# A change to a kernel

A Trainium2 kernel in raw Bass. Each change is traced through the code before it is run; then its result is given, and at the end why.

## The inputs

The reference program's inputs, by name, type and shape:

~~~text
L0_attn_x: float32 [1, 2048, 128]
L0_attn_W_in: float32 [128, 288]
L0_attn_w_conv: float32 [4, 1, 288]
L0_attn_b_conv: float32 [288]
L0_attn_theta: float32 [1, 1, 32, 4, 4]
L0_attn_decay_slopes: float32 [28]
L0_attn_anchor_slopes: float32 [4]
L0_attn_score_scale: float32 [32]
L0_attn_deriv_logits: float32 [3]
L0_attn_norm_scale: float32 [32]
L0_attn_W_re: float32 [16, 4]
L0_attn_W_im: float32 [16, 4]
L0_attn_W_out: float32 [128, 128]
L0_ffn_router_w: float32 [64, 128]
L0_ffn_correction_bias: float32 [64]
L0_ffn_up_w: float32 [64, 128, 64]
L0_ffn_down_w: float32 [64, 64, 128]
L0_ffn_shared_up_w: float32 [128, 256]
L0_ffn_shared_down_w: float32 [256, 128]
L0_c: float32 [1, 128]
L0_wmod: float32 [128, 768]
L1_attn_Wqa: float32 [128, 64]
L1_attn_Wqb: float32 [64, 128]
L1_attn_Wkva: float32 [128, 32]
L1_attn_Wkvb: float32 [32, 64]
L1_attn_Wout: float32 [128, 128]
L1_attn_bout: float32 [128]
L1_ffn_w_router: float32 [128, 8]
L1_ffn_w_gating: float32 [128, 8]
L1_ffn_w_gate: float32 [8, 128, 512]
L1_ffn_w_up: float32 [8, 128, 512]
L1_ffn_w_down: float32 [8, 512, 128]
L1_c: float32 [1, 128]
L1_wmod: float32 [128, 768]
~~~

## The kernel

This version passes the check below. Parts that the changes do not touch are left out, as marked.

~~~python
from contextlib import ExitStack
import concourse.bass as bass
from concourse import mybir
F32 = mybir.dt.float32
BF16 = mybir.dt.bfloat16
F32R = mybir.dt.float32r
ALU = mybir.AluOpType
ACT = mybir.ActivationFunctionType
AX_X = mybir.AxisListType.X
P = 128
T = 2048
D = 128
NT = T // P
CW = 512
NC = T // CW
TPC = CW // P
# ... lines 17 to 22 left out
NLOAD = NPAIR // GP
# ... lines 24 to 28 left out
H1, G1, HD = 16, 4, 8
QL, KVL = 64, 32
HPG = H1 // G1
PRODUCTS = ((0, 0), (0, 1), (1, 0), (1, 1), (0, 2), (2, 0))
# ... lines 33 to 38 stand in the diff
NITEM = len(ITEMS)
LAST_OF = {c: n for n, (c, g) in enumerate(ITEMS)}
E1, F1 = 8, 512
FT = F1 // P
# ... lines 43 to 48 left out
def attention_schedule():
    steps = [(n, j) for n, (c, _) in enumerate(ITEMS) for j in range(TPC * (c + 1))]
    first = {}
    for k, (n, _) in enumerate(steps):
        first.setdefault(n, k)
    stacks, needed = [], []
    for c, g in ITEMS:
# ... lines 56 to 60 left out
    for n, (c, _) in enumerate(ITEMS):
# ... lines 62 to 66 left out
        for k, (what, t, u) in enumerate(blocks):
# ... lines 68 to 76 left out
    for n, (c, _) in enumerate(ITEMS):
# ... lines 78 to 94 left out
def adaln_two_layers(nc, A, out):
    ctx = ExitStack()
    with ctx:
        def sb(name, shape, dt=F32):
            return ctx.enter_context(nc.sbuf_tensor(name, shape, dt))
        def sem(name):
            return ctx.enter_context(nc.semaphore(name))
# ... lines 102 to 104 left out
        hT = sb("hT", [P, PAD + T])
        wslot = sb("wslot", [P, 2, 1536])
        ident = sb("ident", [P, P])
        identb = sb("identb", [P, P], BF16)
# ... lines 109 to 123 left out
        wkvb = sb("wkvb", [KVL, G1 * HD * 2])
        wkk = sb("wkk", [KVL, 3, G1 * HD])
# ... lines 126 to 128 left out
        wkv = sb("wkv", [P, 3, G1 * HD])
# ... lines 130 to 142 left out
        ps = ctx.enter_context(nc.psum_tensor("ps", [P, 8, CW], F32))
# ... lines 144 to 171 left out
        tw = take([T])
        pw = take([T])
# ... lines 174 to 203 left out
        scT = take([T])
        yT = take([T])
        sq0 = take([NBUF, CW])
        prod0 = take([NBUF, CW])
        VTAIL = AW - NT * G1 * 32
        ETAIL = VTAIL - G1 * 3 * NPART * P // 2
        assert at[0] <= ETAIL, at[0]
        at[0] = ETAIL
        spread = take([G1, 3, NPART, P], BF16)
        vaug = take([NT, G1, 32])
        at[0] = 0
        qst = take([NC, G1, 2, CW], BF16)
        kst = take([2, G1, T], BF16)
# ... lines 217 to 222 left out
        ropec = take([T])
        ropes = take([T])
# ... lines 225 to 236 left out
        hs1 = take([2, T], F32R)
        hcw = take([2, 2, T], F32R)
# ... lines 239 to 241 left out
        cwT = take([T])
        cwb = take([2, T])
# ... lines 244 to 250 left out
        y1T = take([T])
        obuf = take([NT, D])
        sc_dram = nc.dram_tensor("root_weights", [E0, T], F32).ap()
        q_dram = nc.dram_tensor("q_parts", [NC, H1, HD, NPART, CW], BF16).ap()
        k_dram = nc.dram_tensor("k_parts", [G1 * HD, NPART, T], BF16).ap()
        cw_dram = nc.dram_tensor("expert_weights", [E1, T], F32).ap()
# ... lines 257 to 262 left out
        ld_c = sem("ld_c")
# ... lines 264 to 268 left out
        ld_nm = [sem(f"ld_nm{g}") for g in range(G1)]
# ... lines 270 to 309 left out
        yg_ready = sem("yg_ready")
# ... lines 311 to 328 left out
        moe_prod = sem("moe_prod")
# ... lines 330 to 333 left out
        hs_lo = [sem(f"hs{l}_lo") for l in range(2)]
        moe_down = sem("moe_down")
        y0_ready = sem("y0_ready")
        y0_tr = sem("y0_tr")
# ... lines 338 to 343 stand in the diff
        ld_k1 = sem("ld_k1")
# ... lines 345 to 350 stand in the diff
        wm_ready = sem("wm_ready")
        bias_ready = sem("bias_ready")
        wo1_ready = sem("wo1_ready")
        q_mm = sem("q_mm")
# ... lines 355 to 362 left out
        split_ready = sem("split_ready")
# ... lines 364 to 393 left out
        STEPS, SLOTS, LAST_SLOTS, STACKS, NEEDED = attention_schedule()
        NFIRST = len(SLOTS[0])
        PRE = NEEDED[0]
        def slot_bank(m):
            return m % 2 if m < NFIRST else (0, 1, 7)[m % 3]
        ORDER = [x for part in SLOTS for x in part] + LAST_SLOTS
        READ = {}
# ... lines 401 to 403 left out
            same = [k for k in range(m) if slot_bank(k) == slot_bank(m)]
            return ORDER[same[-1]] if same else None
        assert [x[2:] for x in ORDER if x[0] == "stack"] == STACKS[PRE:]
        ROPE_AT = (5, 9)
# ... lines 408 to 421 stand in the diff
                masked += 2
                MASKED[s] = masked
        BIAS_AT = 2 * TPC * next(n for n, (c, _) in enumerate(ITEMS) if c > 0)
        HALF = GP * NC
        MU = 2 * GP * NC
        assert MU == 2 * FT * NC
        N_IT0 = NLOAD // 2
        N_IT1 = E1 // 2
        def up0(slot, part, pair):
            return wsp0[:, slot, part, pair * P:(pair + 1) * P]
        def down0(slot, part, pair):
            return wsp0[:, slot, part, GP * P + pair * P:GP * P + (pair + 1) * P]
        def w1(slot, part, which, ft):
            return wsp1[:, slot, part, which * F1 + ft * P:which * F1 + (ft + 1) * P]
        def piece(n):
            return slice(n * CW, (n + 1) * CW)
        def tiles(c):
            return range(TPC * c, TPC * c + TPC)
        def chunk(c):
            return slice(c * CW, (c + 1) * CW)
        col = {n: i for i, n in enumerate(
# ... lines 443 to 458 left out
        def _(sp):
            sp.dma_start(tc("c0"), A["L0_c"].rearrange("a (p b) -> (a p) b", b=1)).then_inc(ld_mod, 16)
            sp.dma_start(tc("c1"), A["L1_c"].rearrange("a (p b) -> (a p) b", b=1)).then_inc(ld_mod, 16)
            sp.dma_start(wmod[:, 0, :], A["L0_wmod"]).then_inc(ld_mod, 16)
            sp.dma_start(wmod[:, 1, :], A["L1_wmod"]).then_inc(ld_mod, 16)
            x_v = A["L0_attn_x"].rearrange("a (n p) d -> p (a n) d", p=P)
# ... lines 465 to 467 left out
            sp.dma_start(ident[:, :], A["ident"]).then_inc(ld_const, 16)
            sp.dma_start(blk[:, :], A["blk"]).then_inc(ld_const, 16)
            sp.dma_start(win, A["L0_attn_W_in"]).then_inc(ld_a, 16)
            sp.dma_start(wcv, A["L0_attn_w_conv"].rearrange("k a c -> a (k c)").broadcast_to(
                [P, TAPS * (2 * D + K0)]).rearrange("p (k c) -> p k c", k=TAPS))\
              .then_inc(ld_a, 16)
            sp.dma_start(tw, A["dist"]).then_inc(ld_a, 16)
            bc = A["L0_attn_b_conv"]
            sp.dma_start(tc("bval"), bc[0:D].rearrange("(p b) -> p b", b=1)).then_inc(ld_small, 16)
            sp.dma_start(tc("bgate"), bc[D:2 * D].rearrange("(p b) -> p b", b=1)).then_inc(ld_small, 16)
            def by_head(dst, lo, n, src):
                sp.dma_start(dst[H0 * lo:H0 * (lo + n), :],
                             src.rearrange("(k h b) -> k h b", h=1, b=1).broadcast_to([n, H0, 1]))\
                  .then_inc(ld_small, 16)
            by_head(tc("bs"), 0, K0, bc[2 * D:2 * D + K0])
            by_head(tc("ss"), 0, K0, A["L0_attn_score_scale"])
            na = A["L0_attn_anchor_slopes"].shape[0]
            by_head(tc("slope"), 0, K0 - na, A["L0_attn_decay_slopes"])
            by_head(tc("slope"), K0 - na, na, A["L0_attn_anchor_slopes"])
            sp.dma_start(theta_c, A["L0_attn_theta"].rearrange("a b k h m -> (a b k h) m")).then_inc(ld_small, 16)
            sp.dma_start(dlog, A["L0_attn_deriv_logits"].rearrange("(a n) -> a n", a=1).broadcast_to([P, 3]))\
              .then_inc(ld_small, 16)
            for i, name in enumerate(("L0_attn_W_re", "L0_attn_W_im")):
                w = A[name].rearrange("(h m) j -> h (m j)", m=M0)
                sp.dma_start(wrows[:, i].rearrange("p m j -> p (m j)"),
                             w.unsqueeze(0).broadcast_to([K0, H0, M0 * H0])).then_inc(ld_small, 16)
            for i in range(2):
                n_v = A["L0_attn_norm_scale"].rearrange("(i h m) -> i h m", i=2, m=M0)[i]
                sp.dma_start(nscale[:, i, :],
                             n_v.unsqueeze(0).broadcast_to([K0, H0, M0])).then_inc(ld_small, 16)
            sp.dma_start(wo0[:, :], A["L0_attn_W_out"]).then_inc(ld_b, 16)
            sp.dma_start(rwn[:, :], A["L0_ffn_router_w"]).then_inc(ld_b, 16)
            sp.dma_start(cbias[:, :], A["L0_ffn_correction_bias"].rearrange("(a n) -> a n", a=1).broadcast_to([P, E0]))\
              .then_inc(ld_b, 16)
            up_v = A["L0_ffn_up_w"].rearrange("e d f -> d e f")
            down_v = A["L0_ffn_down_w"].rearrange("(n two) f d -> (two f) n d", two=2)
# ... lines 504 to 510 left out
            for dst, name in ((wqa[:, :], "L1_attn_Wqa"), (wkva[:, :], "L1_attn_Wkva"),
                              (wqb[:, 0, :], "L1_attn_Wqb"), (wkvb[:, :], "L1_attn_Wkvb"),
                              (wo1[:, :], "L1_attn_Wout"), (wr1[:, 0:E1], "L1_ffn_w_router"),
                              (wr1[:, E1:2 * E1], "L1_ffn_w_gating"), (identb[:, :], "identb"),
                              (maskqk[:, :], "maskqk"), (maskkq[:, :], "maskkq")):
                sp.dma_start(dst, A[name]).then_inc(ld_c, 16)
            sp.dma_start(bo1[:, :], A["L1_attn_bout"].rearrange("(a n) -> a n", a=1).broadcast_to([P, D]))\
              .then_inc(ld_c, 16)
            sp.dma_start(onerow[:, :], A["onerow"]).then_inc(ld_c, 16)
            sp.wait_ge(x1_ready, NC)
            sp.dma_start(wsh[:, 0, :], A["L0_ffn_shared_up_w"]).then_inc(ld_sel, 16)
            sp.dma_start(wsh[:, 1, :].rearrange("p (n d) -> p n d", d=D),
                         A["L0_ffn_shared_down_w"].rearrange("(n p) d -> p n d", p=P)).then_inc(ld_sel, 16)
            sp.dma_start(spread, A["spread"].rearrange("p (g k a m) -> p g k a m", g=G1, k=3, a=NPART))\
# ... lines 525 to 528 left out
            def load_cb(buf, pair):
                for e in range(2):
                    sp.dma_start(cbw[e * I0:(e + 1) * I0, buf, :],
                                 sc_dram[bass.ds(2 * pair + e, 1), :].broadcast_to([I0, T])).then_inc(ld_cb[buf], 16)
# ... lines 533 to 536 left out
            for pair in range(NCBUF, 2 * GP):
                sp.wait_ge(moe_prod, NC * (pair - NCBUF + 1))
                load_cb(pair % NCBUF, pair)
            def refill(it, last):
                for slot in range(2):
# ... lines 542 to 544 left out
                    for k in range(GP):
                        pair = slot * GP + k
                        sp.wait_ge(moe_prod, it * MU + NC * (pair - NCBUF + 1))
                        load_cb(pair % NCBUF, it * (2 * GP) + pair)
            with sp.Fori(1, N_IT0 - 1) as it:
                refill(it, False)
            refill(N_IT0 - 1, True)
            w1_views = [A["L1_ffn_w_gate"], A["L1_ffn_w_up"],
                        A["L1_ffn_w_down"].rearrange("e (n p) d -> e p n d", p=P)]
            def load1(slot, e):
                for which in range(2):
                    sp.dma_start(wslot[:, slot, which * F1:(which + 1) * F1],
                                 w1_views[which][bass.ds(e, 1), :, :].rearrange("a p n -> (a p) n"))\
                      .then_inc(ld_w1[slot], 16)
                sp.dma_start(wslot[:, slot, 2 * F1:3 * F1].rearrange("p (n d) -> p n d", d=D),
                             w1_views[2][bass.ds(e, 1), :, :, :].rearrange("a p n d -> (a p) n d"))\
                  .then_inc(ld_w1[slot], 16)
            sp.wait_ge(moe_down, N_IT0 * MU)
# ... lines 563 to 571 stand in the diff
                for half in range(2):
                    r = half * STRIP + KROWS
                    sp.dma_start(kst[r:r + 2, half, :, CW:T], A["ones"].rearrange("(a b) n -> a b n", a=1)
                                 .broadcast_to([2, G1, T - CW])).then_inc(ld_ones, 16)
                sp.wait_ge(st_k, 16 * (NC - 1))
            def stack_k(part, done):
                for half in range(2):
                    for y, (_, x) in enumerate(PRODUCTS):
                        r = half * STRIP + y * HD
                        sp.dma_start(kst[r:r + HD, half, :, part],
                                     k_dram[:, x, part].rearrange("(g e) t -> e g t", e=HD)).then_inc(done, 16)
            def stack_q(c):
                sp.wait_ge(split_ready, c + 1)
                sp.dma_start(q_dram[c].rearrange("h e a t -> (h e) a t"), q3[:, c]).then_inc(st_q[c], 16)
                sp.wait_ge(st_q[c], 16)
                for half in range(2):
                    heads = q_dram[c].rearrange("(m s) e a t -> s e m a t", s=2)[half]
                    for y, (x, _) in enumerate(PRODUCTS):
                        r = half * STRIP + y * HD
                        sp.dma_start(qst[r:r + HD, c].rearrange("p g a t -> p (g a) t"), heads[:, :, x, :])\
                          .then_inc(ld_q[c], 16)
            def maxima_rows(n):
                c, g = ITEMS[n]
                sp.wait_ge(slot_read, READ["maxima", n])
                for s in range(2):
                    sp.dma_start(qst[KROWS + s:P:STRIP, c, g].rearrange("p a t -> p (a t)"),
                                 nrow[s * HPG * TPC:(s + 1) * HPG * TPC, n % 2, :]).then_inc(ld_nm[n % G1], 16)
# ... lines 599 to 601 left out
            stack_q(1)
            maxima_rows(1)
            stack_k(slice(2 * CW, T), ld_k23)
            for n in range(2, NITEM):
# ... lines 606 to 611 stand in the diff
            def load_cwb(slot, e):
                sp.dma_start(cwb[:, slot, :], cw_dram[bass.ds(e, 1), :].broadcast_to([P, T]))\
                  .then_inc(ld_cwb[slot], 16)
            load_cwb(1, 1)
            with sp.Fori(1, N_IT1) as it:
                for slot in range(2):
                    sp.wait_ge(w1_lo, it * 6 + (3 * slot - 3))
                    load1(slot, it * 2 + slot)
# ... lines 620 to 628 left out
        def _(pool):
# ... lines 630 to 649 left out
                pool.wait_ge(moe_sq, n0 + (k + 1))
                pool.wait_ge(moe_hi, n0 + (k + 1))
                g.tensor_tensor(hid0[:, k % NBUF, 1, :], sq0[:, k % NBUF, :],
                                hid0[:, k % NBUF, 0, :].bitcast(F32), ALU.subtract).then_inc(moe_lo, 1)
# ... lines 654 to 659 stand in the diff
                    continue
                for pair in range(2):
                    pool.wait_ge(p2_exp, 2 * s + pair + 1)
                    corner = probs[:, s % 2, 2 * pair:2 * pair + 2, off:off + P]
                    g.affine_select(corner, corner, [[0, 2], [1, P]], ALU.is_ge, 0.0, 0, -1).then_inc(p2_mask, 1)
                if MASKED[s] == BIAS_AT:
                    pool.wait_ge(wo1_ready, 1)
                    g.tensor_tensor(xt[:, :, :], xt[:, :, :], bo1[:, :].unsqueeze(1).broadcast_to([P, NT, D]), ALU.add)\
                        .then_inc(bias_ready, 1)
# ... lines 669 to 677 stand in the diff
                    if c == 0 and i == 0:
                        pe.wait_ge(ld_const, 32)
                    if c >= 2:
                        pe.wait_ge(ln_h, i * NC + c - 1)
                    for k, t in enumerate(tiles(c)):
                        last = nc.tensor.transpose(ps[:, c % 2, k * P:(k + 1) * P], xn[:, t, :], ident[:, :])
                    last.then_inc(ln_tr, 1)
                    after(c)
            pe.wait_ge(ld_mod, 64)
            pe.wait_ge(scb_ready, 2)
            for l in range(2):
                mm(ps[:, 2, l * P:(l + 1) * P], scb[:, l, :], wmod[:, l, 2 * D:3 * D], start=True, stop=True)
                for n, j in enumerate((0, 1, 3, 4, 5)):
                    last = mm(ps[:, 3, 8 * l + n:8 * l + n + 1], wmod[:, l, j * D:(j + 1) * D],
                              tc("sc0" if l == 0 else "sc1"), start=True, stop=True)
            last.then_inc(mod_mm, 1)
            norm(0)
            def project(bank, grp, c, done):
                for k in range(TAPS):
                    last = mm(ps[:, bank, :], wfold[:, k, grp, :], hT[:, c * CW + k:c * CW + k + CW],
# ... lines 698 to 718 left out
            def mix(c):
                if c == 0:
                    pe.wait_ge(bd_ready, 1)
                if c >= 2:
                    pe.wait_ge(yg_ready, c - 1)
                for n in range(2 * M0):
                    pe.wait_ge(num_ready, 2 * M0 * c + n + 1)
                    last = mm(ps[:, 6 + c % 2, :], bd[:, n // M0, n % M0].rearrange("p k j -> p (k j)"),
                              nums[:, c % 2, n, :], start=(n == 0), stop=(n == 2 * M0 - 1))
                last.then_inc(y_mm, 1)
                for n in range(2 * M0):
                    if n % M0 == 0:
                        pe.wait_ge(sq_ready, 2 * c + n // M0 + 1)
                    last = mm(ps[:, c % 2, :], blk[:, :], sqs[:, n, :], start=(n == 0), stop=(n == 2 * M0 - 1))
                last.then_inc(ss_mm, 1)
            def out0(c):
                pe.wait_ge(yg_ready, c + 1)
# ... lines 736 to 740 left out
                for k, t in enumerate(tiles(c)):
                    last = mm(ps[:, 2 + c % 2, k * P:(k + 1) * P], yg[:, t * P:(t + 1) * P], wo0[:, :],
# ... lines 743 to 745 left out
            nc.tensor.transpose(ps[:, 7, 0:E0], rwn[:, :], ident[0:E0, 0:E0]).then_inc(rw_tr, 1)
# ... lines 747 to 757 left out
            def route0(c):
                pe.wait_ge(ln_h, 1 * NC + c + 1)
                for t in tiles(c):
# ... lines 761 to 767 stand in the diff
            pe.wait_ge(ld_sel, 32)
            def shared_up(n):
                if n >= 2:
                    pe.wait_ge(sh_hid, n - 1)
                mm(ps[:, n % 2, :], wsh[:, 0, (n // NC) * P:(n // NC + 1) * P], rhs(n % NC),
                   start=True, stop=True).then_inc(sh_up, 1)
            def shared_down(n):
# ... lines 775 to 777 left out
                mm(ps[:, 4 + n % NC, :], wsh[:, 1, (n // NC) * P:(n // NC + 1) * P], hid[:, n % 2, :],
# ... lines 779 to 786 left out
            nc.tensor.transpose(ps[0:QL, 2, 0:P], wqa[:, :], ident[:, :])
            nc.tensor.transpose(ps[0:KVL, 3, 0:P], wkva[:, :], ident[:, :]).then_inc(wt_tr, 1)
            pe.wait_ge(wt_ready, 2)
            pe.wait_ge(wk_ready, 6)
            mm(ps[:, 2, 0:2 * D], wqaT[:, :], wqb.rearrange("p a d -> p (a d)"), start=True, stop=True)
# ... lines 792 to 797 stand in the diff
                    last = nc.tensor.transpose(ps[0:E0, c, k * P:(k + 1) * P], b1[:, t, :], ident[:, :])
                last.then_inc(comb_tr, 1)
            for k in range(NPE * NC):
                pair, c = k // NC, k % NC
# ... lines 802 to 805 left out
                for e in range(2):
                    last = mm(ps[e * I0:(e + 1) * I0, c, :],
                              ident[0:E0, 2 * pair + e:2 * pair + e + 1].broadcast_to([E0, I0]),
                              scT[0:E0, chunk(c)], start=True, stop=True, tile_position=(0, e * I0))
                last.then_inc(spread_mm, 1)
            def three(bank, w, x, start, stop):
                mm(bank, w(0), x(0), start=start, stop=False)
                mm(bank, w(0), x(1), start=False, stop=False)
                return mm(bank, w(1), x(0), start=False, stop=stop)
            def look0(k, n0, loads):
# ... lines 816 to 819 left out
                if n0 is None:
                    pe.wait_ge(spread_T, NPE * NC - NC + k + 1)
                else:
                    pe.wait_ge(moe_prod, n0 + (k - 3))
# ... lines 824 to 841 left out
            with pe.Fori(1, N_IT0 - 1) as it:
# ... lines 843 to 848 left out
            for k in range(MU):
                if k + LOOK < MU:
                    look0(k + LOOK, (N_IT0 - 1) * MU, N_IT0 * 4)
                sum0((N_IT0 - 1) * MU, k, k >= MU - NC)
            for c in range(NC):
# ... lines 854 to 856 left out
                for k in range(TPC):
                    last = nc.tensor.transpose(ps[:, 2 + c % 2, k * P:(k + 1) * P],
                                               yT[:, c * CW + k * P:c * CW + (k + 1) * P], ident[:, :])
                last.then_inc(y0_tr, 1)
                if c == 1:
                    pe.wait_ge(y0_ready, NC)
                    spare(6, 7)
                if c == NC - 1:
                    spare(8, 7)
            def queries(c):
# ... lines 867 to 874 left out
                mm(ps[:, b, :], wq[:, 0, :], rhs(c), start=True, stop=True)
                mm(ps[:, b + 1, :], wq[:, 1, :], rhs(c), start=True, stop=True).then_inc(q_mm, 1)
            def keys():
                pe.wait_ge(y0_ready, NC)
                for kind in range(2):
                    for c in range(NC):
                        pe.wait_ge(ln_h, 2 * NC + c + 1)
                        last = mm(ps[32 * c:32 * c + 32, 6 + kind, :], wkv[:, kind, :], rhs(c), start=True, stop=True,
                                  tile_position=(0, 32 * c))
                last.then_inc(k_mm, 1)
            def values_all():
                for t in range(NT):
                    last = mm(ps[:, 6, t * 32:(t + 1) * 32], hT[:, PAD + t * P:PAD + (t + 1) * P], wkv[:, 2, :],
                              start=True, stop=True)
                last.then_inc(v_mm, 1)
            def after_turn(c):
                if c == 0:
                    spare(6, 7)
                elif c < NC - 1:
                    queries(c - 1)
                else:
                    spare(6, 7)
            def stack(e, b):
                c, g, kind = STACKS[e]
                r = slice(0, P) if kind else slice(32 * c, 32 * c + 32)
                for a in range(NPART):
                    last = mm(b, spread[r, g, kind, a, :], (q3[:, c, a, :] if kind else k3[r, a, :]),
                              start=(a == 0), stop=(a == NPART - 1))
                return last
            def stacks_before():
                pe.wait_ge(ld_e, 16)
                for e in range(PRE):
                    if STACKS[e][2]:
                        pe.wait_ge(split_ready, 1)
                    else:
                        pe.wait_ge(stack_ready, 1)
                        spare(6, 0)
# ... lines 912 to 914 left out
            def slot(what):
# ... lines 916 to 923 left out
                if what[0] == "stack":
                    e = PRE + READ[what] - 1
                    pe.wait_ge(split_ready, STACKS[e][0] + 1)
                    stack(e, b).then_inc(stack_mm, 1)
                    return
                if what[0] in ("scores", "diag", "below3", "below12"):
                    _, n, t, u, i = what
                    c, g = ITEMS[n]
                    pe.wait_ge(stack_ready, NEEDED[n])
                    if c > 0:
                        pe.wait_ge(ld_ones, 16 * 2)
                        pe.wait_ge(ld_k1, 16 * 2 * len(PRODUCTS))
                        if c > 1:
                            pe.wait_ge(ld_k23, 16 * 2 * len(PRODUCTS))
# ... lines 938 to 946 stand in the diff
                    if what[0] == "scores":
                        last = pairs(0, t, u * CW, CW)
                    elif what[0] == "below3":
# ... lines 950 to 953 left out
                    else:
                        for k in range(TPC):
                            pairs(k * P, TPC * c + k, c * CW + k * P, P, stop=False)
                        last = mm(b, identb[:, :], maskqk[:, :].unsqueeze(1).broadcast_to([P, TPC, P]),
                                  start=False, stop=True, skip_group_check=True)
                elif what[0] == "maxima":
                    pe.wait_ge(nm_ready, what[1] + 1)
                    last = nc.tensor.transpose(b[0:2 * HPG * TPC, 0:P // 2].bitcast(BF16),
                                               nm2.rearrange("p s n -> p (s n)"), identb[:, :])
                elif what[0] == "out":
                    n = what[1]
                    pe.wait_ge(o_copy, n + 1)
                    for k in range(TPC):
                        last = nc.tensor.transpose(b[:, k * P:(k + 1) * P], oT[:, n % 2, k * P:(k + 1) * P],
                                                   ident[:, :])
                elif what[0] == "turned":
                    c = what[1]
                    pe.wait_ge(slot_read, READ["out", LAST_OF[c]])
                    for k, t in enumerate(tiles(c)):
                        last = nc.tensor.transpose(b[:, k * P:(k + 1) * P], otok[:, t, :], ident[:, :])
                else:
                    c = what[1]
                    pe.wait_ge(slot_read, READ["turned", c])
                    for k in range(TPC):
                        last = mm(b[:, k * P:(k + 1) * P], oTT[:, c % 2, k * P:(k + 1) * P], wo1[:, :],
                                  start=True, stop=True)
                last.then_inc(slot_mm, 1)
            def sum_scores(s, pair):
                n, j = STEPS[s]
                c, g = ITEMS[n]
# ... lines 984 to 986 left out
                for i in range(2):
                    r = slice(STRIP * i, STRIP * i + MROWS)
                    last = mm(ps[:, 2 + 2 * pair + i, off:CW], kst[r, i, g, j * P:(j + 1) * P],
                              qst[r, c, g, pair, off:CW], start=True, stop=True)
                last.then_inc(p2_mm, 1)
            def values(s):
                n, j = STEPS[s]
                c, g = ITEMS[n]
# ... lines 995 to 1002 left out
                for i in range(HPG):
                    last = mm(ps[32 * i:32 * i + 32, 6, off:CW], vaug[:, j, g, :],
# ... lines 1005 to 1007 left out
            norm(2, after_turn)
            keys()
            queries(2)
            spare(8, 0)
            stacks_before()
            for what in SLOTS[0]:
# ... lines 1014 to 1017 left out
            for s, (n, j) in enumerate(STEPS):
                beside = SLOTS[s + 1]
                if j == 0:
                    pe.wait_ge(ld_nm[n % G1], 32 * (n // G1 + 1))
# ... lines 1022 to 1032 left out
            values(len(STEPS) - 1)
            for what in LAST_SLOTS:
                slot(what)
            def route1(c):
                pe.wait_ge(ln_h, 3 * NC + c + 1)
                for t in tiles(c):
# ... lines 1039 to 1046 stand in the diff
                    last = mm(ps[:, 4 + c, k * P:(k + 1) * P], cw[:, t, 0:1].broadcast_to([P, P]), ident[:, :],
                              is_transpose=True, start=True, stop=True)
                last.then_inc(cw_tr, 1)
            for t in range(NT):
                last = nc.tensor.transpose(ps[0:E1, t // TPC, t % TPC * P:(t % TPC + 1) * P], cw[:, t, :],
                                           ident[:, :])
            last.then_inc(cw_tr, 1)
            pe.wait_ge(cwT_ready, 1)
            def look1(k, n0, w_parts, h_parts):
# ... lines 1056 to 1059 left out
                if n0 is not None:
# ... lines 1061 to 1090 left out
            for c in range(NC):
# ... lines 1092 to 1094 left out
                for k in range(TPC):
                    last = nc.tensor.transpose(ps[:, 2 + c % 2, k * P:(k + 1) * P],
                                               y1T[:, c * CW + k * P:c * CW + (k + 1) * P], ident[:, :])
                last.then_inc(y1_tr, 1)
        @block.scalar
        def _(act):
# ... lines 1101 to 1107 left out
            def norm(i, after=lambda c: None):
                l, j = i // 2, 2 * (i % 2)
                if i == 0:
                    act.wait_ge(mod_ready, 1)
                for c in range(NC + 1):
                    if c < NC:
                        act.wait_ge(ln_var, i * NC + c + 1)
                        a(sd[:, TPC * c:TPC * c + TPC], mv[:, TPC * c:TPC * c + TPC, 1], ACT.Sqrt).then_inc(ln_sd, 1)
                    if c >= 1:
                        b = c - 1
                        act.wait_ge(ln_tr, i * NC + b + 1)
                        if i % 2:
                            a((hs0, hs1)[l][:, 0, chunk(b)], ps[:, b % 2, :], ACT.Identity,
                              bias=modc[:, l, j:j + 1], scale=modc[:, l, j + 1:j + 2])
                        a(hT[:, PAD + b * CW:PAD + (b + 1) * CW], ps[:, b % 2, :], ACT.Identity,
                          bias=modc[:, l, j:j + 1], scale=modc[:, l, j + 1:j + 2]).then_inc(ln_h, 1)
                        after(b)
            act.wait_ge(ld_mod, 64)
            a(tiny[:, 2:4], tiny[:, 0:2], ACT.Silu).then_inc(silu_c, 1)
            norm(0)
# ... lines 1128 to 1206 left out
            a(wkv.rearrange("p a d -> p (a d)"), ps[:, 3, 0:3 * G1 * HD], ACT.Copy).then_inc(wm_ready, 1)
# ... lines 1208 to 1213 left out
            def square_unit(n0, k):
                act.wait_ge(moe_prod, n0 + (k + 1))
                a(sq0[:, k % NBUF, :], prod0[:, k % NBUF, :], ACT.Square).then_inc(moe_sq, 1)
                a(hid0[:, k % NBUF, 0, :], prod0[:, k % NBUF, :], ACT.Square).then_inc(moe_hi, 1)
            def units0(n0, loads, last_iteration):
                for k in range(MU):
                    square_unit(n0, k)
                    half, u = k // HALF, k % HALF
# ... lines 1222 to 1226 left out
            for c in range(NC):
                if c == 0:
                    act.wait_ge(moe_down, N_IT0 * MU)
                a(yT[:, chunk(c)], ps[:, 4 + c, :], ACT.Copy, scale=modc[:, 0, 4:5]).then_inc(y0_ready, 1)
            def stack_copy(e, bank):
                act.wait_ge(stack_mm, e + 1)
                c, g, kind = STACKS[e]
                if kind:
                    a(qst[:, c, g, kind - 1, :], ps[:, bank, :], ACT.Copy).then_inc(stack_ready, 1)
# ... lines 1236 to 1294 left out
            def units1(n0, nb, it2, last_iteration):
                for k in range(MU):
# ... lines 1297 to 1300 left out
                    half, u = k // HALF, k % HALF
# ... lines 1302 to 1321 left out
        def _(dve):
# ... lines 1323 to 1332 left out
            def norm(i, ready, counted=False):
                for c in range(NC + 1):
                    if c < NC:
                        if not counted:
                            ready(c)
                            for t in tiles(c):
                                step(v.bn_stats(stats[:, t, :], xt[:, t, :]))
                        settle()
                        for t in tiles(c):
                            step(v.bn_aggr(mv[:, t, :], stats[:, t, :]))
                        settle()
                        m = mv[:, TPC * c:TPC * c + TPC, 1]
                        v.tensor_scalar(m, m, EPS, None, ALU.add).then_inc(ln_var, 1)
                    if c >= 1:
                        b = c - 1
                        ts = slice(TPC * b, TPC * b + TPC)
                        dve.wait_ge(ln_sd, i * NC + b + 1)
                        chain(v.reciprocal(rstd[:, ts], sd[:, ts]))
                        for t in tiles(b):
                            last = v.tensor_scalar(xn[:, t, :], xt[:, t, :], mv[:, t, 0:1], rstd[:, t:t + 1],
                                                   ALU.subtract, ALU.mult)
                        last.then_inc(ln_xn, 1)
            dve.wait_ge(silu_c, 1)
            for l in range(2):
                v.tensor_copy(scb[:, l, :], tiny[:, 2 + l:3 + l].broadcast_to([P, P])).then_inc(scb_ready, 1)
# ... lines 1358 to 1435 left out
            def gated(c):
# ... lines 1437 to 1441 left out
                v.tensor_tensor(yg[:, chunk(c)], ps[:, 6 + c % 2, :], fac[:, 1, :], ALU.mult).then_inc(yg_ready, 1)
# ... lines 1443 to 1459 left out
            chain(v.scalar_tensor_tensor(tc("sp"), tc("lsl"), tc("esl"), tc("rsl"), ALU.mult, ALU.mult))
            chain(v.tensor_tensor(tc("sp"), tc("sp"), tc("zsl"), ALU.add))
            chain(v.scalar_tensor_tensor(tc("sp"), tc("slope"), 0.0, tc("sp"), ALU.max, ALU.add))
# ... lines 1463 to 1511 left out
            def low0(slot, n, count):
                dve.wait_ge(w0_hi, count)
# ... lines 1514 to 1573 left out
            def prod_unit(n0, it, k, first):
# ... lines 1575 to 1581 left out
                v.scalar_tensor_tensor(prod0[:, k % NBUF, :], ps[:, k % 4, :], 0.0, cbw[:, pair % NCBUF, chunk(c)],
                                       ALU.max, ALU.mult).then_inc(moe_prod, 1)
            def units0(n0, it, loads, last_iteration, first=False):
                for k in range(MU):
                    prod_unit(n0, it, k, first)
                    half, u = k // HALF, k % HALF
# ... lines 1588 to 1600 left out
            def rope_mult(c):
                b, bank = c % 2, 4 - 2 * (c % 2)
# ... lines 1603 to 1605 left out
                elif c >= 2:
                    dve.wait_ge(split_ready, c - 1)
                v.tensor_tensor(ra[:, b, :], ps[:, bank, :], ropec[:, chunk(c)], ALU.mult).then_inc(rope_done, 1)
                v.tensor_tensor(rb[:, b, :], ps[:, bank + 1, :], ropes[:, chunk(c)], ALU.mult).then_inc(rope_done, 1)
            def rope_rest(c):
# ... lines 1611 to 1613 left out
                split(q3[:, c], ra[:, b, :]).then_inc(split_ready, 1)
# ... lines 1615 to 1627 left out
            def slot(what):
# ... lines 1629 to 1634 left out
                if what[0] in ("scores", "diag", "below3", "below12"):
                    _, n, t, u, i = what
# ... lines 1637 to 1654 left out
                elif what[0] == "maxima":
                    n = what[1]
                    if n >= 2:
                        dve.wait_ge(ld_nm[(n - 2) % G1], 32 * ((n - 2) // G1 + 1))
# ... lines 1659 to 1683 left out
            def maxima(n, count):
                dve.wait_ge(slot_read, count)
# ... lines 1686 to 1694 left out
            for what in SLOTS[0]:
# ... lines 1696 to 1698 left out
            for s in range(len(STEPS)):
                for what in SLOTS[s + 1]:
# ... lines 1701 to 1705 left out
            for what in LAST_SLOTS:
                slot(what)
            norm(3, None, counted=True)
            low_h(1)
            def low1(slot, n, count):
                dve.wait_ge(w1_hi, count)
# ... lines 1712 to 1719 left out
            chain(v.tensor_tensor(lgv, l4, sm[:, 0, :].unsqueeze(2).broadcast_to([P, 2 * NT, E1]), ALU.subtract))
# ... lines 1721 to 1725 left out
            chain(v.tensor_tensor(exv, exv, sm[:, 2, :].unsqueeze(2).broadcast_to([P, 2 * NT, E1]), ALU.mult))
# ... lines 1727 to 1730 left out
            v.tensor_tensor(cw, cw, sm[:, 4, 0:NT].unsqueeze(2).broadcast_to([P, NT, E1]), ALU.mult)\
# ... lines 1732 to 1749 left out
            def units1(n0, nb, it1, last_iteration):
                for k in range(MU):
                    n = (n0, k + 1) if k + 1 < MU else (nb, 0)
                    if n[0] is not None:
                        prod_hid(*n)
                    low_hid(n0, k)
                    half, u = k // HALF, k % HALF
                    if last_iteration and half:
                        continue
                    to = (half + 1) % 2
                    if u in (6, 8, 10, 12):
                        c = (u - 6) // 2
                        low_stream(to, c, it1 * (2 * NC) + ((half + 1) * NC + c))
                    if u in (4, 6, 8, 10):
                        prod_stream(to, (u - 4) // 2, it1 * 16 + 16)
                    if u in (5, 7, 9):
                        m = (u - 5) // 2
                        low1(to, m, it1 * 6 + (3 * half + 4 + m))
# ... lines 1768 to 1788 left out
def _constants():
    import numpy as np
    f32 = np.float32
    def bf16_bits(x):
        return (x.astype(f32).view(np.uint32) >> 16).astype(np.uint16)
    ident = np.eye(P, dtype=f32)
    i = np.arange(P)
    later = (i[None, :] > i[:, None])
    pos = np.arange(T, dtype=f32)
    dist = np.broadcast_to(pos[None, :], (P, T)).copy()
    n_anchor = 4
    dist[0:(K0 - n_anchor) * H0] = (T - 1 - pos)[None, :]
    freq = (1.0 / np.float32(10000.0) ** (np.arange(0, HD, 2, dtype=f32) / f32(HD))).astype(f32)
    ang = (pos[:, None] * freq[None, :]).astype(f32).astype(np.float64)
    d = i % HD
    cos = np.cos(ang).astype(f32).T[d // 2]
    sin = np.sin(ang).astype(f32).T[d // 2] * np.where(d % 2 == 0, -1.0, 1.0).astype(f32)[:, None]
    spread = np.zeros((P, G1, 3, NPART, P), f32)
    for g in range(G1):
        for e in range(HD):
            for a, (x, y) in enumerate(PRODUCTS):
                for strip in range(2):
                    m = STRIP * strip + a * HD + e
                    for c in range(NC):
                        spread[32 * c + g * HD + e, g, 0, y, m] = 1.0
                    for pair in range(2):
                        spread[(HPG * g + 2 * pair + strip) * HD + e, g, 1 + pair, x, m] = 1.0
    onerow = ((i % STRIP >= KROWS) & (i % STRIP < MROWS)).astype(f32)[:, None]
# ... lines 1817 to 1822 stand in the diff
        "maskqk": bf16_bits(np.where(later, -BIG, 0.0)), "maskkq": bf16_bits(np.where(later.T, -BIG, 0.0)),
        "blk": (i[:, None] // H0 == i[None, :] // H0).astype(f32), "dist": dist,
        "ropec": np.ascontiguousarray(cos, dtype=f32), "ropes": np.ascontiguousarray(sin, dtype=f32),
    }
def kernel(**inputs):
    import numpy as np
# ... lines 1829 to 1832 left out
    every = {name: np.ascontiguousarray(inputs[name]) for name in _INS}
    every.update(_constants())
    for name, a in every.items():
        arrays[f"in_{name}"] = a
        aps[name] = nc.dram_tensor(f"in_{name}", a.shape, mybir.dt.from_np(a.dtype), kind="ExternalInput").ap()
        if a.dtype == np.uint16:
            aps[name] = aps[name].bitcast(BF16)
    out = nc.dram_tensor("out_0", (1, T, D), F32, kind="ExternalOutput").ap()
# ... lines 1841 to 1843 left out
~~~

## The check

Each version is built for the chip and then run in the instruction-level simulator with its race detector on. The run must end, and the outputs must be finite and agree with the reference within bounds. A version can fail by a data race, a semaphore race, a deadlock, NaN or inf, wrong values, a read of memory that it has not written, or a refusal by the build. The simulator fills memory that was never written with NaN and refuses most reads of bytes that still belong to an earlier tile. The race detector takes semaphore waits and drains, with what follows from them, as order. Queue order serves between TensorE's matmuls and transposes, except in the row-tile case below; on another engine it does not order a compute instruction's write after an earlier compute instruction's read, whatever the distance. It also counts as data races, when nothing orders them, two engines on one PSUM bank and 32-partition quadrant, reads included; two matmuls from different row tiles of one tiling mode into one bank and quadrant; and two Pool instructions in which different Q7 cores both read or both write the same 16 partitions, the cores being counted from each operand's start partition. A wait on an engine's compute instruction covers its earlier compute instructions. Most reads of SBUF or PSUM bytes last written under another tensor's name are refused, padding included.

## Change 1, to the kernel above

~~~diff
--- before.py
+++ after.py
@@ -33,6 +33,7 @@
 NPART = 3
 KROWS = len(PRODUCTS) * HD
 MROWS = KROWS + 2
+QZERO = (NC - 1) * G1 * 2 * CW
 STRIP = 64
 ITEMS = tuple((c, g) for c in range(NC - 1) for g in range(G1 - 1)) + tuple((NC - 1, g) for g in range(G1))
 ITEMS += tuple((c, G1 - 1) for c in range(NC - 2, -1, -1))
@@ -338,6 +339,7 @@
         x2_ready = sem("x2_ready")
         wk_ready = sem("wk_ready")
         vzero = sem("vzero")
+        ld_pad = sem("ld_pad")
         st_k = sem("st_k")
         st_q = [None] + [sem(f"st_q{c}") for c in range(1, NC)]
         ld_ones = sem("ld_ones")
@@ -345,6 +347,7 @@
         ld_k23 = sem("ld_k23")
         ld_q = [None] + [sem(f"ld_q{c}") for c in range(1, NC)]
         p2_mask = sem("p2_mask")
+        kzero = sem("kzero")
         wt_tr = sem("wt_tr")
         wt_ready = sem("wt_ready")
         wm_mm = sem("wm_mm")
@@ -408,14 +411,7 @@
         def light(s):
             n, j = STEPS[s]
             return j - TPC * ITEMS[n][0] >= 2
-        SPARE = []
-        for k, part in enumerate(SLOTS):
-            spare = 1 if k == 0 else 0
-            if k >= 2 and light(k - 2):
-                n, j = STEPS[k - 2]
-                spare = j - TPC * ITEMS[n][0]
-            SPARE += [spare > min(x, spare - 1) and (k == 0 or x < spare) for x in range(len(part))]
-        SPARE += [False] * len(LAST_SLOTS)
+        WIDE = [k >= 2 and light(k - 2) for k, part in enumerate(SLOTS) for _ in part] + [False] * len(LAST_SLOTS)
         MASKED, masked = {}, 0
         for s, (n, j) in enumerate(STEPS):
             if j >= TPC * ITEMS[n][0]:
@@ -563,9 +559,17 @@
             sp.dma_start(ropec, A["ropec"]).then_inc(ld_rope, 16)
             sp.dma_start(ropes, A["ropes"]).then_inc(ld_rope, 16)
             sp.dma_start(ropek, A["ropek"].rearrange("p (a t) -> p a t", a=2)).then_inc(ld_rope, 16)
-            for slot in range(2):
-                load1(slot, slot)
+            sp.wait_ge(moe_prod, N_IT0 * MU)
+            zeros = A["zeros"]
+            for half in range(2):
+                r = half * STRIP
+                sp.dma_start(kst[r + MROWS:r + STRIP, half, :, CW:T],
+                             zeros[:, 0:G1 * (T - CW)].rearrange("a (g t) -> a g t", g=G1)
+                             .broadcast_to([STRIP - MROWS, G1, T - CW])).then_inc(ld_pad, 16)
+                sp.dma_start(qst[r + KROWS:r + STRIP, 1:NC].rearrange("p c g a t -> p (c g a t)"),
+                             zeros.broadcast_to([STRIP - KROWS, QZERO])).then_inc(ld_pad, 16)
             def store_k():
+                sp.wait_ge(ld_pad, 16 * 4)
                 sp.wait_ge(ksplit_ready, 1)
                 for c in range(1, NC):
                     sp.dma_start(k_dram[:, :, chunk(c)], k3[32 * c:32 * c + 32]).then_inc(st_k, 16)
@@ -606,6 +610,9 @@
                 maxima_rows(n)
                 if n < NC:
                     stack_q(n)
+                if n == NC:
+                    for slot in range(2):
+                        load1(slot, slot)
             sp.wait_ge(cwT_ready, 1)
             sp.dma_start(cw_dram, cwT[0:E1, :]).then_inc(st_cw, 16)
             sp.wait_ge(st_cw, 16)
@@ -654,6 +661,10 @@
             with pool.Fori(0, N_IT0) as it:
                 for k in range(MU):
                     low_unit(it * MU, k)
+            pool.wait_ge(split_ready, 2)
+            g.memset(kst[STRIP:P, 0].rearrange("p g t -> p (g t)").bitcast(F32), 0.0).then_inc(kzero, 1)
+            g.memset(kst[0:STRIP, 1].rearrange("p g t -> p (g t)").bitcast(F32), 0.0).then_inc(kzero, 1)
+            pool.wait_ge(kzero, 2)
             for s, (n, j) in enumerate(STEPS):
                 off = (j - TPC * ITEMS[n][0]) * P
                 if off < 0:
@@ -669,9 +680,12 @@
         @block.tensor
         def _(pe):
             mm = nc.tensor.matmul
-            def spare(count, bank):
+            def spare(count, bank, one=identb):
                 for _ in range(count):
-                    mm(ps[:, bank, :], identb[:, :], identb[:, :].unsqueeze(1).broadcast_to([P, TPC, P]), start=True, stop=True)
+                    if one is identb:
+                        mm(ps[:, bank, :], identb[:, :], identb[:, :].unsqueeze(1).broadcast_to([P, TPC, P]), start=True, stop=True)
+                    else:
+                        mm(ps[:, bank, 0:P], one[:, :], one[:, :], start=True, stop=True)
             def norm(i, after=lambda c: None):
                 for c in range(NC):
                     pe.wait_ge(ln_xn, i * NC + c + 1)
@@ -761,7 +775,13 @@
                     last = mm(ps[:, 4 + t // 8, (t % 8) * E0:(t % 8 + 1) * E0],
                               hT[:, PAD + t * P:PAD + (t + 1) * P], rwT[:, :], start=True, stop=True)
                 last.then_inc(lg_mm, 1)
-            norm(1, lambda c: route0(c - 1) if c else None)
+            def between0(c):
+                if c:
+                    route0(c - 1)
+                else:
+                    spare(6, 7, ident)
+            spare(20, 7, ident)
+            norm(1, between0)
             route0(NC - 1)
             def rhs(c):
                 return hT[:, PAD + c * CW:PAD + (c + 1) * CW]
@@ -792,6 +812,7 @@
             mm(ps[:, 3, 0:3 * G1 * HD], wkvaT[:, :], wkk.rearrange("p a d -> p (a d)"), start=True, stop=True)\
                 .then_inc(wm_mm, 1)
             pe.wait_ge(wm_ready, 2)
+            spare(18, 0)
             pe.wait_ge(comb_ready, 1)
             for c in range(NC):
                 for k, t in enumerate(tiles(c)):
@@ -938,9 +959,12 @@
                         pe.wait_ge(ld_q[c], 16 * 2 * len(PRODUCTS))
                     if m == 0:
                         pe.wait_ge(stack_ready, NEEDED[n])
-                    r = slice(STRIP * (i % 2), STRIP * (i % 2) + KROWS)
-                    if SPARE[m]:
+                    if m < NFIRST:
                         spare(1, slot_bank(m))
+                    if WIDE[m]:
+                        pe.wait_ge(kzero, 2)
+                        pe.wait_ge(ld_pad, 16 * 4)
+                    r = slice(0, P) if WIDE[m] else slice(STRIP * (i % 2), STRIP * (i % 2) + KROWS)
                     def pairs(at_, tq, k0, kw, stop=True):
                         return mm(b[:, at_:at_ + kw], qst[r, tq // TPC, g, i // 2, tq % TPC * P:(tq % TPC + 1) * P],
                                   kst[r, i % 2, g, k0:k0 + kw], start=True, stop=stop, skip_group_check=not stop)
@@ -1039,8 +1063,15 @@
                     last = mm(ps[:, 2, t * 2 * E1:(t + 1) * 2 * E1], hT[:, PAD + t * P:PAD + (t + 1) * P], wr1[:, :],
                               start=True, stop=True)
                 last.then_inc(lg1_mm, 1)
-            norm(3, lambda c: route1(c - 1) if c else None)
+            def between1(c):
+                if c:
+                    route1(c - 1)
+                else:
+                    spare(4, 7)
+            spare(24, 7)
+            norm(3, between1)
             route1(NC - 1)
+            spare(20, 7)
             pe.wait_ge(cw_ready, 1)
             for c in range(NC):
                 for k, t in enumerate(tiles(c)):
@@ -1817,6 +1848,7 @@
     ropek = np.stack([x.reshape(P, NC, CW)[0:32].transpose(1, 0, 2).reshape(P, CW) for x in (cos, sin)], 1)
     return {
         "spread": bf16_bits(spread.reshape(P, -1)), "onerow": np.ascontiguousarray(onerow),
+        "zeros": np.zeros((1, QZERO), np.uint16),
         "ones": bf16_bits(np.ones((1, T - CW), f32)),
         "ropek": np.ascontiguousarray(ropek.reshape(P, -1), dtype=f32),
         "ident": ident, "identb": bf16_bits(ident),
~~~

### Trace

1. The hunks in order.
- Constant QZERO = 3*4*2*512 = 12288.
- Semaphores `ld_pad` and `kzero`.
- `SPARE` becomes `WIDE`, True for slots of part k when `light(k-2)`.
- SP: `load1(0,0)`, `load1(1,1)` move to loop trip n == NC. Four zero DMAs go into kst and qst, and `store_k` first waits `ld_pad` 64.
- Pool: wait `split_ready` 2, two memsets of kst, wait `kzero` 2.
- PE: `spare` gains a form with `ident`. New spares on bank 7 stand around norm(1) and norm(3), and on bank 0 after `wm_ready`. Wide score matmuls read rows 0:P.
- Host: a "zeros" array.

2. Arithmetic of the wide matmul. KROWS = 48, MROWS = 50, STRIP = 64. It contracts qst[0:128] with kst[0:128, half], so the foreign strip of kst must be zero and the own rows 48..63 must give zero. kst[64:128, 0] and kst[0:64, 1] are zeroed by the memsets over all T. For c > 0, qst rows 48:64 and 112:128 are zeroed over 1:NC, while kst rows 48,49 are one and 50:64 are zero for CW:T. 0*1 + 0*0 adds nothing, and q of the foreign strip meets zeros. Values hold and are finite.

3. Chunk 0 is skipped by the zero DMAs. For qst, `a(qst[:, c, g, kind - 1, :], ps[:, bank, :], ACT.Copy)` writes all 128 rows, and `spread` has no column for m in 48..63 of a strip, so those rows are zero. For kst[..., 0:CW], the copy of kind 0 is left out. The `onerow` constant is one at rows 48,49 and zero at 50..63 of each strip, which suits a copy of whole strips, but the row range is not visible.

4. Could `maxima_rows` put non-zero values in qst rows 48,49 before a wide read? It waits `slot_read` for READ["maxima", n], which follows all score slots of n, and it touches only (c, g) of item n. Each (c, g) is one item. Those matmuls are read out before the DMA starts, so both the value and the write-after-read hold.

5. Zero DMA against maxima and stack rows: all are issued by SP, and DMA completion is not FIFO. `store_k` opens with `sp.wait_ge(ld_pad, 16 * 4)`; four DMAs at 16 give exactly 64, so no partial count is used. `stack_q` rows are 0..47 of a strip, disjoint from the padding. `ones` rows 48,49 are disjoint from 50:64.

6. Bytes under the zero DMAs. qst spans 4*4*2*512*2 = 32768 bytes from offset 0, and kst 32768 more. What layer-0 tensors lie there? Before them stands `sp.wait_ge(moe_down, N_IT0 * MU)`, the last MoE sum, and now `moe_prod` at its final value, so weights, cbw, hid0, prod0 and sq0 are finished. yT is still written and transposed afterwards. Its offset is in left-out lines; it comes late in its section, after scT and just before sq0 and prod0. Nothing printed puts it below 64 KiB.

7. DMA shapes. kst[50:64, half, :, 512:2048] is [14, 4, 1536]; the source is zeros[:, 0:6144] as [1, 4, 1536] broadcast to 14. qst[48:64, 1:4] flattens to [16, 12288]. Both match. A DMA may start at partition 50. "zeros" is uint16, so the alias is BF16.

8. Pool. [64, 8192] bf16 viewed as [64, 4096] F32 is legal, in SBUF. Cores: the first memset starts at 64, the second at 0, and they share no 16-partition group. Against earlier `low_unit` writes to hid0 with all 128 partitions, other cores may have written the same group. `pool.wait_ge(split_ready, 2)` follows DVE's rope of chunk 1, which follows norm(2), hence y0 transposes, the sums and `moe_lo`; this orders them. Yet could waiting here hang the masks? Queries use banks 2 to 5, which `sum_scores` also uses, so the ropes' reads of those banks must be done before the step loop; chunk 1 is available before any p2_exp is needed. The wait on `kzero` then separates the memsets from `affine_select`.

9. PE waits for wide reads: `kzero` 2, `ld_pad` 64, plus the existing `ld_q`, `ld_k1`, `ld_k23`, `ld_ones`. Wide parts have k >= 2, and neither wait depends on later PE work. `WIDE` is flattened like ORDER with LAST_SLOTS appended, so index m fits.

10. Moved load1. n == 4 lies in range(2, 16). SP reaches it after `maxima_rows(4)`. The DVE consumer `low1` is defined after `norm(3, None, counted=True)`, thus after attention. The ACT consumer is left out. Counts on `ld_w1` are the same, and wslot's earlier readers are older still.

11. `spare(20, 7, ident)` before norm(1): who reads bank 7? mix(3) writes 6+3%2 = 7, gated(3) reads it and increments `yg_ready` to 4. out0(3) waits `yg_ready` 4. The router transpose into bank 7 precedes the mixes, which must already follow its reader. ident is loaded under `ld_const`. The form is F32 with 128 columns, one bank. between0(0) adds six more, while norm(1) uses 0,1 and route0 uses 4,5.

12. `spare(18, 0)`: bank 0 was last used by shared_up, whose reader signals `sh_hid`; the wait in shared_down is in unseen lines but is needed for its operand. identb is in the `ld_c` group, whose wait must be for the full total before wqa is transposed.

13. `spare(24, 7)` directly after LAST_SLOTS has no wait. Slots use (0, 1, 7)[m % 3]. Is an unread slot in bank 7? Score blocks per item are 4c+3, times 4 heads: sum over four g and four c is 16*(3+7+11+15) = 576. Add 16 maxima, 16 out, 4 turned, 4 projections and 12-3 = 9 stacks: 625. The last m is 624, 624 % 3 = 0, bank 0. m = 623 is bank 7, the "turned" slot, and the projection starts with `pe.wait_ge(slot_read, READ["turned", c])`. So bank 7 has been read when the spares start. The count rests partly on an unseen schedule, so this is the tightest place.

14. The remaining spares: between1(0) and spare(20, 7) meet norm(3) on banks 0,1 and route1 on bank 2. Bank 7 next gets the cw transpose, also TensorE, in queue order. The spare in slots with m < NFIRST writes the slot's own bank, which has already been waited for, before its start=True matmul.

15. Weighing: no printed line yields a fault. The riskiest new access is `spare(24, 7)` after the last slots, closed by the `slot_read` wait on "turned" together with the last projection being in bank 0; behind it stand yT's offset and the kst chunk 0 padding rows. The forecast is a pass, with a data race as the leading alternative.

Verdict before the run: it passes the check (chance of passing: 75 in 100).

### Result

The version passed the check.

## Why change 1 passed

A near version failed with a data race:

~~~text
RaceCondition: Single-core race (core 0)
READ(identb) without proper synchronization with prior op WRITE(identb) that updates ld_c to 128, but this READ only waited on ld_c >= 0. The prior op is SDMA packets on HWDGE queue of SP (qSPDynamicHW) engines 0,1,2,3,4,5,6,7,8,9,10,11,12,13,14,15 (#39 on engine 0).
Prior Instruction I-91 :  SP DMACopy out=[dt.bfloat16@identb_set:[[128, 128], [1, 128]]] in=[dt.bfloat16@in_identb_set:[[128, 128], [1, 128]]] queue=qSPDynamicHW mode=Copy oob_is_err=True cce_op=AluOpType.bypass single_packet=False ant_dge_precooked=True  update:S[ld_c]+=16
[cut]
~~~

From that version to this one:

~~~diff
--- before.py
+++ after.py
@@ -665,4 +665,5 @@
             g.memset(kst[STRIP:P, 0].rearrange("p g t -> p (g t)").bitcast(F32), 0.0).then_inc(kzero, 1)
             g.memset(kst[0:STRIP, 1].rearrange("p g t -> p (g t)").bitcast(F32), 0.0).then_inc(kzero, 1)
+            pool.wait_ge(kzero, 2)
             for s, (n, j) in enumerate(STEPS):
                 off = (j - TPC * ITEMS[n][0]) * P
@@ -680,7 +681,10 @@
         def _(pe):
             mm = nc.tensor.matmul
-            def spare(count, bank):
+            def spare(count, bank, one=identb):
                 for _ in range(count):
-                    mm(ps[:, bank, :], identb[:, :], identb[:, :].unsqueeze(1).broadcast_to([P, TPC, P]), start=True, stop=True)
+                    if one is identb:
+                        mm(ps[:, bank, :], identb[:, :], identb[:, :].unsqueeze(1).broadcast_to([P, TPC, P]), start=True, stop=True)
+                    else:
+                        mm(ps[:, bank, 0:P], one[:, :], one[:, :], start=True, stop=True)
             def norm(i, after=lambda c: None):
                 for c in range(NC):
@@ -776,7 +780,6 @@
                     route0(c - 1)
                 else:
-                    spare(6, 7)
-            pe.wait_ge(yg_ready, NC)
-            spare(24, 7)
+                    spare(6, 7, ident)
+            spare(20, 7, ident)
             norm(1, between0)
             route0(NC - 1)
~~~

The change could most easily have broken at its first warm-up matmuls, before `norm(1, between0)`. The near version ran `spare(24, 7)` there and `spare(6, 7)` inside it, both reading `identb`.

`identb` is the eighth DMA on `ld_c`, so 8*16 = 128, the value in the message. TensorE had waited only for `ld_c >= 0`. The cut message does not name the reading instruction; likely it is the first matmul of `spare(24, 7)`.

The passing version calls `spare(20, 7, ident)` and `spare(6, 7, ident)`. `ident` arrives under `ld_const`, and TensorE already executed `pe.wait_ge(ld_const, 32)` in `norm(0)`.

The deciding rule comes from the message and the check: data loaded by an SP DMA needs a completion-semaphore wait by its reader, or by an engine whose later signal the reader waits for. The Trainium skill's DMA page agrees that only the full increment means landed data.

The near version's `pe.wait_ge(yg_ready, NC)` could go, because `out0` for c = 3 waits `yg_ready` 4. That covers the last Vector read of bank 7 by `gated`.

The later spares on `identb` follow use of the `ld_c` weights, whose wait is not printed.

The trace in hindsight. The forecast was right. Step 11 reached the deciding place: it closes bank 7 with `yg_ready` 4 and says "ident is loaded under `ld_const`". It does not quote `pe.wait_ge(ld_const, 32)`, nor ask why `identb` would be too early there. Recounted: 16*36 = 576, the total 625, 624 % 3 = 0, 623 % 3 = 2, 3*4*2*512 = 12288, and 16 items. Steps 3, 4, 6, 10, 12, 13 and 14 rested partly on left-out lines: the copy of kind 0, `READ`, yT's offset, the Scalar consumer, the `ld_c` wait, the schedule, and the bank wait inside `slot`. The pass settles these doubts for the simulator; no chip run is shown.

To carry over. When warm-up matmuls are inserted earlier in a TensorE stream, check that the engine has already waited for the load of the constant they read, and that the last reader of their PSUM bank has been waited for.
